# A change to a kernel

A Trainium2 kernel in Tile. Each change is traced through the code before it is run; then its result is given, and at the end why.

## The inputs

From the reference program:

~~~python
kernel_name = 'mk_seq_preln_d1_jaxref_r8_09df77'
_drawn_inputs = setup_inputs
def setup_inputs(seed: int=0):
    np.random.seed(seed)
    _w = jnp.asarray
    def _L0_attn_setup():
        import jax, jax.numpy as jnp
        import numpy as np
        HIDDEN = 512
        HEADS = 32
        D_K = HIDDEN // HEADS
        key = jax.random.key(seed)
        ks = jax.random.split(key, 5)
        scale = 1.0 / np.sqrt(HIDDEN)
        x = jax.random.normal(ks[0], (2, 256, HIDDEN), dtype=jnp.float32)
        w_q = jax.random.uniform(ks[1], (HIDDEN, HIDDEN), jnp.float32, -scale, scale)
        w_k = jax.random.uniform(ks[2], (HIDDEN, HIDDEN), jnp.float32, -scale, scale)
        w_v = jax.random.uniform(ks[3], (HIDDEN, HIDDEN), jnp.float32, -scale, scale)
        w_o = jax.random.uniform(ks[4], (HIDDEN, HIDDEN), jnp.float32, -scale, scale)
        return {'x': x, 'w_q': w_q, 'w_k': w_k, 'w_v': w_v, 'w_o': w_o}
    _L0_attn_in = _L0_attn_setup()
    def _L0_ffn_setup():
        import jax, jax.numpy as jnp
        import numpy as np
        import math
        SQRT7 = math.sqrt(7.0)
        EPS = 1e-05
        def int4_quant(x):
            beta = jnp.mean(jnp.abs(x), axis=-1, keepdims=True)
            x_q = jnp.clip(jnp.round(x * SQRT7 / (beta + EPS)), -8, 7)
            return x_q * (beta * SQRT7) / SQRT7
        def int8_quant(x):
            gamma = jnp.max(jnp.abs(x), axis=-1, keepdims=True)
            x_q = jnp.clip(jnp.round(x * 127.0 / (gamma + EPS)), -128, 127)
            return x_q * gamma / 127.0
        def bitlinear(x, w, scale):
            w_mean = jnp.mean(jnp.abs(w))
            w_q = jnp.clip(jnp.round(w / (w_mean + EPS)), -1.0, 1.0)
            w_eff = w_q * w_mean * scale
            return jnp.einsum('...i,oi->...o', x, w_eff)
        key = jax.random.key(seed)
        ks = jax.random.split(key, 4)
        H, I = (512, 1376)
        B, S = (2, 256)
        x = jax.random.normal(ks[0], (B, S, H), dtype=jnp.float32)
        w_gate = jax.random.uniform(ks[1], (I, H), jnp.float32, -1.0, 1.0) / np.sqrt(H)
        w_up = jax.random.uniform(ks[2], (I, H), jnp.float32, -1.0, 1.0) / np.sqrt(H)
        w_down = jax.random.uniform(ks[3], (H, I), jnp.float32, -1.0, 1.0) / np.sqrt(I)
        ones = jnp.ones((1,), jnp.float32)
        return {'x': x, 'w_gate': w_gate, 'w_up': w_up, 'w_down': w_down, 's_gate': ones, 's_up': ones, 's_down': ones}
    _L0_ffn_in = _L0_ffn_setup()
    _d = {'L0_attn_x': _L0_attn_in['x'], 'L0_attn_w_q': _L0_attn_in['w_q'], 'L0_attn_w_k': _L0_attn_in['w_k'], 'L0_attn_w_v': _L0_attn_in['w_v'], 'L0_attn_w_o': _L0_attn_in['w_o'], 'L0_ffn_w_gate': _L0_ffn_in['w_gate'], 'L0_ffn_w_up': _L0_ffn_in['w_up'], 'L0_ffn_w_down': _L0_ffn_in['w_down'], 'L0_ffn_s_gate': _L0_ffn_in['s_gate'], 'L0_ffn_s_up': _L0_ffn_in['s_up'], 'L0_ffn_s_down': _L0_ffn_in['s_down']}
    _x0 = _d['L0_attn_x']
    _d['L0_attn_x'] = jax.random.normal(jax.random.fold_in(jax.random.key(seed), 1), (2, 1024, 512), dtype=_x0.dtype)
    del _x0
    return _d
def setup_inputs(seed=0):
    import zlib
    import numpy as np
    out = dict(_drawn_inputs(seed))
    spreads = {}
    factors = {}
    for name, (base, spread) in spreads.items():
        noise = np.random.default_rng([zlib.crc32(name.encode()), seed]).standard_normal(out[name].shape)
        drawn = base * np.exp(spread * noise) if base else spread * noise
        out[name] = jnp.asarray(drawn.astype(out[name].dtype))
    for name, factor in factors.items():
        out[name] = (out[name] * factor).astype(out[name].dtype)
    return out
~~~

## The kernel

This version passes the check below.

~~~python
import math
from collections import deque
from contextlib import ExitStack
import concourse.bass as bass
import concourse.tile as tile
from concourse import mybir
from concourse._compat import with_exitstack
from concourse.masks import make_identity
F32 = mybir.dt.float32
F32R = mybir.dt.float32r
BF16 = mybir.dt.bfloat16
FP8 = mybir.dt.float8e4
I32 = mybir.dt.int32
AF = mybir.ActivationFunctionType
ALU = mybir.AluOpType
AX = mybir.AxisListType
PSUM = bass.MemoryType.PSUM
DRAM = bass.MemoryType.DRAM
P = 128
SQRT7 = math.sqrt(7.0)
EPS = 1e-5
MAGIC = 1.5 * 2.0**23
RSQRT_SEED = 0x5F3759DF
SWAP16 = list(range(16, 32)) + list(range(16))
class Fillers:
    def __init__(self):
        self.now = 0
        self.front, self.waiting, self.back = [], deque(), []
        self.done = set()
        self.scores = 0
        self.held = []
        self.kind = "o"
    @staticmethod
    def task(name, gen, after=()):
        return {"name": name, "gen": gen, "after": set(after), "wake": 0, "take": False, "kind": "", "short": False}
    def add(self, name, gen, after=(), back=False):
        (self.back if back else self.waiting).append(self.task(name, gen, after))
    def _bank(self):
        self.held = [x for x in self.held if x[1] is None or x[1] > self.now]
        kinds = [k for k, _ in self.held]
        if "o" not in kinds:
            return "o"
        return "s" if kinds.count("s") < self.scores else ""
    def _ready(self, task):
        if task["wake"] > self.now or not task["after"] <= self.done:
            return False
        return not task["take"] or self._bank()
    def _step(self, task, where):
        if task["take"]:
            task["take"] = False
            task["kind"] = self.kind = self._bank()
            self.held.append((task["kind"], None))
        try:
            what = next(task["gen"])
        except StopIteration:
            where.remove(task)
            self.done.add(task["name"])
            return 0.0
        if what[0] == "pe":
            return what[1]
        if what[0] == "gap":
            task["wake"] = self.now + what[1]
        elif what[0] == "take":
            task["take"] = True
            task["short"] = len(what) > 1
        else:
            task["short"] = False
            self.held.remove((task["kind"], None))
            self.held.append((task["kind"], self.now + 1))
        return 0.0
    def _fill(self, width):
        while self.waiting and len(self.front) < width:
            self.front.append(self.waiting.popleft())
    def run(self, budget, width=5, short=False):
        for task in list(self.back):
            if self._ready(task):
                self._step(task, self.back)
        self._fill(width)
        while budget > 0:
            task = next((t for t in self.front if self._ready(t) and t["short"] >= short), None)
            if task is None:
                break
            budget -= self._step(task, self.front)
            self._fill(width)
        self.now += 1
        return budget
    def turn(self):
        for task in list(self.back):
            if self._ready(task):
                self._step(task, self.back)
        self._fill(6)
        for task in list(self.front):
            while task in self.front and self._ready(task):
                if self._step(task, self.front):
                    break
        self.now += 1
    def ensure(self, *names):
        while not set(names) <= self.done:
            before = self.now
            self.run(1e9)
            assert self.now - before < 2 and self.now < 1e5, names
@with_exitstack
def kernel_body(
    ctx: ExitStack,
    tc: tile.TileContext,
    x: bass.AP,
    wqT: bass.AP,
    wkT: bass.AP,
    wvT: bass.AP,
    woT: bass.AP,
    wgT: bass.AP,
    wuT: bass.AP,
    wdT: bass.AP,
    s_gate: bass.AP,
    s_up: bass.AP,
    s_down: bass.AP,
    out: bass.AP,
):
    nc = tc.nc
    ctx.enter_context(tc.manual_schedule())
    B, S, H = x.shape
    I = wgT.shape[1]
    NT = S // P
    KC = H // P
    NG = H // P
    QB = 512
    NQ = S // QB
    TQ = QB // P
    FC = (I + P - 1) // P
    SCALE = 0.25
    LEAD = 2
    const = ctx.enter_context(tc.tile_pool(name="const", bufs=1))
    sb = ctx.enter_context(tc.tile_pool(name="sb", bufs=1))
    sp = ctx.enter_context(tc.tile_pool(name="sp", bufs=3))
    dram = ctx.enter_context(tc.tile_pool(name="dram", bufs=1, space=DRAM))
    ps_s = ctx.enter_context(tc.tile_pool(name="ps_s", bufs=3, space=PSUM))
    ps_a = ctx.enter_context(tc.tile_pool(name="ps_a", bufs=1, space=PSUM))
    ps_o = ctx.enter_context(tc.tile_pool(name="ps_o", bufs=1, space=PSUM))
    fill = Fillers()
    eye = sb.tile([P, 512], F32, tag="tmp", name="eye", bufs=3)[:, :P]
    make_identity(nc, eye)
    identb = const.tile([P, P], BF16, name="identb")
    nc.vector.tensor_copy(identb, eye)
    identr = const.tile([P, P], F32R, name="identr")
    nc.vector.tensor_copy(identr, eye)
    ident = identr.bitcast(F32)
    onesr = const.tile([P, P], F32R, name="onesr")
    nc.vector.memset(eye, 1.0)
    nc.vector.tensor_copy(onesr, eye)
    ones = onesr.bitcast(F32)
    lowrow = const.tile([P, 1], F32, name="lowrow")
    nc.vector.memset(lowrow, -1.0)
    for i in range(4):
        nc.vector.memset(lowrow[32 * i : 32 * i + 16, :], 0.0)
    second = const.tile([P, 1], I32, name="second")
    nc.vector.memset(second, 1)
    for i in range(4):
        nc.vector.memset(second[32 * i : 32 * i + 16, :], 0)
    negmagic = const.tile([P, 1], F32, name="negmagic")
    nc.vector.memset(negmagic, -MAGIC)
    mcols = [const.tile([P, TQ, P], F32R, name=f"mcols{k}") for k in range(2)]
    vst = [const.tile([P, 2, 4, 4, 32], F32, name=f"vst{k}") for k in range(1)]
    for m in mcols:
        nc.gpsimd.memset(m.bitcast(F32), 0.0)
    for v in vst:
        for s in range(2):
            nc.gpsimd.memset(v[:, s, :, :, 16 * (1 - s) : 16 * (1 - s) + 16], 1.0)
    s_sb = []
    wscale = [const.tile([P, 1], F32, name=f"wscale{m}") for m in range(3)]
    wg = const.tile([P, KC, I], FP8, name="wg")
    wu = const.tile([P, KC, I], FP8, name="wu")
    wd = const.tile([P, FC, H], FP8, name="wd")
    def wide(name):
        return sb.tile([P, 512], F32, tag="wide", name=name, bufs=6)
    def scores_psum(name):
        return ps_s.tile([P, 2, QB], F32, tag="s", name=name)
    def spare(name, dtype=F32, cols=512):
        if fill.kind == "s":
            return ps_s.tile([P, 2 * cols], dtype, tag="s", name=name)[:, :cols]
        return ps_o.tile([P, cols], dtype, tag="o", name=name)
    def inverse_root(dst, var, k, name):
        a = sp.tile([P, k], F32, tag="ra", name=f"ra_{name}")
        t = sp.tile([P, k], F32, tag="rt", name=f"rt_{name}")
        y = sp.tile([P, k], F32, tag="ry", name=f"ry_{name}")
        nc.vector.tensor_scalar(a, var, EPS, None, ALU.add)
        nc.vector.tensor_scalar(
            t.bitcast(I32), a.bitcast(I32), 1, None, ALU.logical_shift_right
        )
        nc.vector.tensor_scalar(
            y.bitcast(I32), t.bitcast(I32), -1, RSQRT_SEED, ALU.mult, ALU.add
        )
        for i in range(3):
            nc.vector.tensor_tensor(t, y, y, ALU.mult)
            nc.vector.scalar_tensor_tensor(t, t, -0.5, a, ALU.mult, ALU.mult)
            nc.vector.scalar_tensor_tensor(dst if i == 2 else y, t, 1.5, y, ALU.add, ALU.mult)
    xnT = {}
    def norm_inputs(b, half, fast):
        if half == 0:
            xnT[b] = sb.tile([P, KC, S], F32, tag="xnT", name=f"xnT{b}")
        tiles = range(4 * half, 4 * half + 4)
        xs = {}
        for t in tiles:
            xs[t] = wide(f"x_{b}_{t}")
            nc.sync.dma_start(xs[t], x[b, t * P : (t + 1) * P, :])
        yield ("gap", 4)
        mv = sp.tile([P, 4, 2], F32, tag="mv1", name=f"mv1_{b}_{half}")
        for i, t in enumerate(tiles):
            st = sp.tile([P, 6], F32, tag="bn", name=f"bn1_{b}_{t}")
            nc.vector.bn_stats(st, xs[t])
            nc.vector.bn_aggr(mv[:, i, :], st)
            yield ("gap", 1)
        r = sp.tile([P, 4], F32, tag="rstd1", name=f"rstd1_{b}_{half}")
        inverse_root(r, mv[:, :, 1], 4, f"1_{b}_{half}")
        yield ("gap", 0)
        for i, t in enumerate(tiles):
            xn = sb.tile([P, H], F32, tag="tmp", name=f"xn_{b}_{t}", bufs=3)
            (nc.vector if fast else nc.gpsimd).tensor_scalar(
                xn, xs[t], mv[:, i, 0:1], r[:, i : i + 1], ALU.subtract, ALU.mult
            )
            yield ("gap", 2)
            yield ("take",)
            ps = spare(f"psx_{b}_{t}")
            for c in range(KC):
                nc.tensor.transpose(ps[:, c * P : (c + 1) * P], xn[:, c * P : (c + 1) * P], ident)
            nc.scalar.copy(
                xnT[b][:, :, t * P : (t + 1) * P], ps.rearrange("p (c t) -> p c t", c=KC)
            )
            yield ("pe", 700.0)
            yield ("give",)
    qD = {
        (b, g, h): dram.tile([2, 8 * 32, QB], F32, name=f"qD_{b}_{g}_{h}")
        for b in range(B)
        for g in range(NG)
        for h in range(NQ)
    }
    kD = {(b, g): dram.tile([8 * 32, S], F32, name=f"kD_{b}_{g}") for b in range(B) for g in range(NG)}
    vD = {
        (b, g, s): dram.tile([P, NT, P], F32, name=f"vD_{b}_{g}_{s}")
        for b in range(B)
        for g in range(NG)
        for s in range(2)
    }
    wt = {}
    def proj_weights(ap, g, name):
        w = sb.tile([P, KC, P], F32, tag="w", name=name, bufs=4)
        nc.sync.dma_start(
            w, ap.rearrange("(c p) e -> p c e", p=P)[:, :, g * P : (g + 1) * P]
        )
        return w
    def project_qk(b, g, which, h):
        if which == 1 and h == 1:
            w = wt.pop((b, g))
        else:
            w = proj_weights((wqT, wkT)[which], g, f"w{'qk'[which]}_{b}_{g}_{h}")
            if which == 1:
                wt[b, g] = w
            yield ("gap", 4)
        yield ("take",)
        name = f"{'qk'[which]}_{b}_{g}_{h}"
        ps = spare(f"ps{name}")
        for c in range(KC):
            nc.tensor.matmul(
                ps, w[:, c, :], xnT[b][:, c, h * QB : (h + 1) * QB], start=(c == 0), stop=(c == KC - 1)
            )
            if c < KC - 1:
                yield ("pe", 860.0)
        hi = sb.tile([P, QB], F32R, tag="hi", name=f"hi_{name}", bufs=2)
        lo = sb.tile([P, QB], F32R, tag="lo", name=f"lo_{name}", bufs=2)
        full = sb.tile([P, QB], F32, tag="full", name=f"full_{name}", bufs=1)
        nc.scalar.copy(full, ps)
        nc.gpsimd.tensor_copy(hi, full)
        nc.gpsimd.tensor_tensor(lo, full, hi.bitcast(F32), ALU.subtract)
        yield ("pe", 860.0)
        yield ("give",)
        yield ("gap", 3)
        for l, part in enumerate((hi, lo)):
            if which == 0:
                dst = qD[b, g, h][l].rearrange("(e a d) q -> a e d q", a=2, d=16)
                for a in range(2):
                    nc.sync.dma_start(dst[a], part.bitcast(F32))
            else:
                dst = kD[b, g].rearrange("(e l d) q -> l e d q", l=2, d=16)[l]
                nc.sync.dma_start(dst[:, :, h * QB : (h + 1) * QB], part.bitcast(F32))
            yield ("gap", 1)
    def doubled(w, s, name):
        d = sb.tile([P, 2, QB], F32, tag="e", name=name, bufs=4)[:, 0, :]
        d = d.rearrange("p (c r a d) -> p c r a d", c=KC, r=4, a=2)
        src = w.rearrange("p c (r s d) -> p c r s d", s=2, d=16)[:, :, :, s, :]
        for a in range(2):
            nc.gpsimd.tensor_copy(d[:, :, :, a, :], src)
        return d.rearrange("p c r a d -> p c (r a d)")
    def first_qk(n, which, h, w):
        b, hq, g, s = steps[n]
        name = f"{'qk'[which]}1_{n}_{h}"
        ps = spare(f"ps{name}")
        for c in range(KC):
            nc.tensor.matmul(
                ps, w[:, c, :], xnT[b][:, c, h * QB : (h + 1) * QB], start=(c == 0), stop=(c == KC - 1)
            )
        if which == 0:
            qst[n] = [sb.tile([P, QB], F32R, tag="qst", name=f"qst_{n}_{l}", bufs=6) for l in range(2)]
            nc.scalar.copy(qst[n][0], ps)
            nc.vector.tensor_tensor(qst[n][1], ps, qst[n][0].bitcast(F32), ALU.subtract)
            return
        if h == 0:
            kst[n] = sb.tile([P, S], F32R, tag="kst", name=f"kst_{n}", bufs=3)
        hi = sb.tile([P, QB], F32R, tag="hi", name=f"hi_{name}", bufs=2)
        nc.scalar.copy(hi, ps)
        nc.vector.scalar_tensor_tensor(
            kst[n][:, h * QB : (h + 1) * QB], hi.bitcast(F32), lowrow, ps, ALU.mult, ALU.add
        )
    def step_k(n):
        b, _, g, s = steps[n]
        return kD[b, g].rearrange("(r s e) q -> s r e q", r=4, s=2)[s]
    def project_v(b, g, half):
        w = proj_weights(wvT, g, f"wv_{b}_{g}_{half}")
        yield ("gap", 4)
        yield ("take",)
        ps = spare(f"psv_{b}_{g}_{half}")
        for i in range(4):
            t = 4 * half + i
            for c in range(KC):
                nc.tensor.matmul(
                    ps[:, i * P : (i + 1) * P],
                    xnT[b][:, c, t * P : (t + 1) * P],
                    w[:, c, :],
                    start=(c == 0),
                    stop=(c == KC - 1),
                )
            if i < 3:
                yield ("pe", 940.0)
        v = vst[0]
        src = ps.rearrange("p (t r s d) -> p t r s d", t=4, r=4, s=2)
        for s in range(2):
            nc.scalar.copy(v[:, s, :, :, 16 * s : 16 * s + 16], src[:, :, :, s, :])
        for s in range(2):
            nc.scalar.dma_start(
                vD[b, g, s][:, 4 * half : 4 * half + 4, :],
                v[:, s].rearrange("p t r e -> p t (r e)"),
            )
        yield ("pe", 940.0)
        yield ("give",)
    steps = [
        (b, h, g, s) for b in range(B) for h in range(NQ) for g in range(NG) for s in range(2)
    ]
    kst, qst, vt = {}, {}, {}
    pm, mrow = {}, {}
    def load_k(n):
        kst[n] = sb.tile([P, S], F32R, tag="kst", name=f"kst_{n}", bufs=3)
        nc.sync.dma_start(kst[n].bitcast(F32), step_k(n))
    def load_q(n):
        b, h, g, s = steps[n]
        qst[n] = []
        for l in range(2):
            q = sb.tile([P, QB], F32R, tag="qst", name=f"qst_{n}_{l}", bufs=6)
            rows = qD[b, g, h][l].rearrange("(r s e) q -> s r e q", r=4, s=2)[s]
            nc.sync.dma_start(q.bitcast(F32), rows)
            qst[n].append(q)
    def load_v(n):
        b, h, g, s = steps[n]
        vt[n] = sb.tile([P, NT, 4, 32], F32, tag="v", name=f"v_{n}", bufs=2)
        nc.sync.dma_start(vt[n].rearrange("p t r e -> p (t r e)"), vD[b, g, s].rearrange("p t e -> p (t e)"))
    def max_scores(n, i):
        kh, t = divmod(i, TQ)
        if i == 0:
            pm[n] = sp.tile([P, TQ, 2, 4], F32, tag="pm", name=f"pm_{n}")
        ps = [scores_psum(f"psm_{n}_{i}_{j}") for j in range(2)]
        for l in range(2):
            for r in range(4):
                rows = slice(32 * r, 32 * r + 32)
                nc.tensor.matmul(
                    ps[r // 2][:, r % 2, :],
                    qst[n][l][rows, t * P : (t + 1) * P],
                    kst[n][rows, kh * QB : (kh + 1) * QB],
                    start=(l == 0),
                    stop=(l == 1),
                )
        for j in range(2):
            nc.vector.tensor_reduce(
                pm[n][:, t, kh, 2 * j : 2 * j + 2], ps[j], AX.X, ALU.max, negate=True
            )
    def max_parts(n):
        m = sp.tile([P, TQ, 4], F32, tag="m", name=f"m_{n}")
        p = pm.pop(n)
        nc.vector.tensor_tensor(m, p[:, :, 0, :], p[:, :, 1, :], ALU.min)
        cols = mcols[n % 2].rearrange("p t (r c) -> p t r c", r=4)
        nc.vector.tensor_copy(cols[:, :, :, 0], m)
        nc.vector.tensor_tensor(cols[:, :, :, 1], m, cols[:, :, :, 0].bitcast(F32), ALU.subtract)
    def max_rows(n):
        yield ("take", "short")
        ps = spare(f"psn_{n}")
        for t in range(TQ):
            nc.tensor.matmul(
                ps[:, t * P : (t + 1) * P], mcols[n % 2][:, t, :], identr, start=True, stop=True
            )
        mrow[n] = sb.tile([P, QB], F32R, tag="mrow", name=f"mrow_{n}", bufs=2)
        nc.scalar.copy(mrow[n], ps)
        yield ("pe", 700.0)
        yield ("give",)
    probs = {}
    def exp_scores(n, i):
        ps = [scores_psum(f"pse_{n}_{i}_{j}") for j in range(2)]
        for l in range(3):
            for r in range(4):
                rows = slice(32 * r, 32 * r + 32)
                if l < 2:
                    left, right = kst[n][rows, i * P : (i + 1) * P], qst[n][l][rows, :]
                else:
                    rows = slice(32 * r, 32 * r + 2)
                    left, right = onesr[rows, :], mrow[n][rows, :]
                nc.tensor.matmul(
                    ps[r // 2][:, r % 2, :], left, right, start=(l == 0), stop=(l == 2)
                )
        probs[n, i] = []
        for j in range(2):
            e = sb.tile([P, 2, QB], F32, tag="e", name=f"e_{n}_{i}_{j}", bufs=4)
            nc.scalar.activation(e, ps[j], AF.Exp, scale=SCALE)
            probs[n, i].append(e)
    acc, po, OT = {}, {}, {}
    def weigh_values(n, i):
        if i == 0:
            acc[n] = ps_a.tile([P, QB], F32, tag="a", name=f"pso_{n}")
        e = probs.pop((n, i))
        for r in range(4):
            nc.tensor.matmul(
                acc[n][32 * r : 32 * r + 32, :],
                vt[n][:, i, r, :],
                e[r // 2][:, r % 2, :],
                start=(i == 0),
                stop=(i == NT - 1),
            )
        if i == NT - 1:
            po[n] = sb.tile([P, QB], F32, tag="po", name=f"po_{n}", bufs=3)
            nc.scalar.copy(po[n], acc[n])
    def normalise(n):
        b, h, g, _ = steps[n]
        p0, p1 = po.pop(n - 1), po.pop(n)
        dD = dram.tile([4, 2, QB], F32, name=f"dD_{n}")
        rD = dram.tile([4, 2, QB], F32, name=f"rD_{n}")
        yield ("gap", 3)
        for s, p in enumerate((p0, p1)):
            nc.sync.dma_start(dD[:, s, :], p[16 * (1 - s) :: 32, :])
        yield ("gap", 3)
        k = 8 * QB // P
        den = sp.tile([P, k], F32, tag="den", name=f"den_{n}", bufs=2)
        nc.sync.dma_start(den, bass.AP(dD.tensor, dD.offset, [[k, P], [1, k]]))
        yield ("gap", 4)
        nc.vector.copy_predicated(p0, second.to_broadcast([P, QB]), p1)
        nc.vector.reciprocal(den, den)
        yield ("gap", 2)
        nc.sync.dma_start(bass.AP(rD.tensor, rD.offset, [[k, P], [1, k]]), den)
        yield ("gap", 3)
        rden = sb.tile([P, QB], F32, tag="rden", name=f"rden_{n}", bufs=1)
        nc.sync.dma_start(
            rden, bass.AP(rD.tensor, rD.offset, [[QB, 8], [0, 16], [1, QB]])
        )
        yield ("gap", 4)
        OT[b, h, g] = sb.tile([P, QB], F32, tag="OT", name=f"OT_{b}_{h}_{g}", bufs=5)
        nc.gpsimd.tensor_tensor(OT[b, h, g], p0, rden, ALU.mult)
    def normalise_last(n):
        b, h, g, _ = steps[n]
        p0, p1 = po.pop(n - 1), po.pop(n)
        den = sb.tile([P, QB], F32, tag="rden", name=f"den_{n}", bufs=1)
        nc.scalar.copy(den, acc.pop(n))
        ot = sb.tile([P, QB], F32, tag="OT", name=f"OT_{b}_{h}_{g}", bufs=5)
        for i in range(TQ):
            cols = slice(i * P, (i + 1) * P)
            nc.vector.copy_predicated(den[:, cols], second.to_broadcast([P, P]), p0[:, cols])
            nc.vector.copy_predicated(p0[:, cols], second.to_broadcast([P, P]), p1[:, cols])
            nc.vector.stream_shuffle(den[:, cols], den[:, cols], SWAP16)
            nc.vector.reciprocal(den[:, cols], den[:, cols])
            nc.vector.tensor_tensor(ot[:, cols], p0[:, cols], den[:, cols], ALU.mult)
        OT[b, h, g] = ot
    wo = []
    def load_wo():
        for g in range(NG):
            t = const.tile([P, H], F32, name=f"wo{g}")
            nc.sync.dma_start(t, woT[g * P : (g + 1) * P, :])
            wo.append(t)
        yield ("gap", 1)
    mats = (
        [
            (ap, [(c, n, P, min(512, I - n)) for c in range(KC) for n in range(0, I, 512)])
            for ap in (wgT, wuT)
        ]
        + [(wdT, [(c, 0, min(P, I - c * P), H) for c in range(FC)])]
    )
    wsum, whalf = {}, {}
    def load_raw(engine, m, i, name):
        ap, parts = mats[m]
        c, n, rows, cols = parts[i]
        t = sb.tile([P, 512], F32, tag=name, name=f"{name}{m}_{c}_{n}", bufs=2)
        engine.dma_start(t[:rows, :cols], ap[c * P : c * P + rows, n : n + cols])
        return t
    def weight_sums():
        for m in range(3):
            wsum[m] = const.tile([P, 12], F32, name=f"wsum{m}")
            nc.gpsimd.memset(wsum[m], 0.0)
        todo = [(m, i) for m in range(3) for i in range(len(mats[m][1]))]
        raw = deque()
        for k in range(len(todo) + 1):
            if k < len(todo):
                raw.append(load_raw(nc.scalar, *todo[k], "raw"))
            if k >= 1:
                m, i = todo[k - 1]
                c, n, rows, cols = mats[m][1][i]
                junk = sb.tile([P, 512], BF16, tag="junk", name=f"junk{m}_{i}", bufs=1)
                nc.scalar.activation(
                    junk[:rows, :cols],
                    raw.popleft()[:rows, :cols],
                    AF.Abs,
                    accum_out=wsum[m][:rows, i : i + 1],
                )
            yield ("gap", 2)
    def weight_means():
        tot = sp.tile([P, 3], F32, tag="wtot", name="wtot")
        for m in range(3):
            nc.vector.tensor_reduce(tot[:, m : m + 1], wsum[m], AX.X, ALU.add)
        yield ("take", "short")
        ps = spare("pswm")
        nc.tensor.matmul(ps[:, 0:3], ones, tot, start=True, stop=True)
        mean = sp.tile([P, 3], F32, tag="wmean", name="wmean")
        nc.vector.tensor_scalar(mean, ps[:, 0:3], 1.0 / (I * H), None, ALU.mult)
        yield ("pe", 200.0)
        yield ("give",)
        for m in range(3):
            nc.vector.tensor_tensor(wscale[m], mean[:, m : m + 1], s_sb[m], ALU.mult)
        h = const.tile([P, 3, 2], F32, name="whalf")
        nc.vector.tensor_scalar(h[:, :, 0], mean, EPS, 0.5, ALU.add, ALU.mult)
        nc.vector.tensor_scalar(h[:, :, 1], h[:, :, 0], -1.0, None, ALU.mult)
        whalf[0] = h
    def weight_quant(m):
        h = whalf[0]
        raw = {}
        parts = mats[m][1]
        raw[0] = load_raw(nc.gpsimd, m, 0, "raws")
        yield ("gap", 2)
        for i, (c, n, rows, cols) in enumerate(parts):
            if i + 1 < len(parts):
                raw[i + 1] = load_raw(nc.gpsimd, m, i + 1, "raws")
            w = raw.pop(i)[:rows, :cols]
            low = sb.tile([P, 512], BF16, tag="low", name=f"low{m}_{i}", bufs=1)[:rows, :cols]
            high = sb.tile([P, 512], BF16, tag="high", name=f"high{m}_{i}", bufs=1)[:rows, :cols]
            nc.gpsimd.tensor_scalar(low, w, h[:rows, m, 1:2], None, ALU.is_lt)
            nc.gpsimd.tensor_scalar(high, w, h[:rows, m, 0:1], None, ALU.is_gt)
            nc.gpsimd.tensor_tensor(
                (wg, wu, wd)[m][:rows, c, n : n + cols], high, low, ALU.subtract, saturate=False
            )
            yield ("gap", 4)
    x2, stat = {}, {}
    def output_proj(b, h, tiles):
        k = f"{b}_{h}_{tiles[0]}"
        w = len(tiles)
        xr = {}
        def residual(i):
            t = h * TQ + i
            xr[i] = wide(f"xr_{b}_{t}")
            nc.sync.dma_start(xr[i], x[b, t * P : (t + 1) * P, :])
        residual(tiles[0])
        mv = sp.tile([P, TQ, 2], F32, tag="mv2", name=f"mv2_{k}", bufs=2)[:, :w, :]
        for j, i in enumerate(tiles):
            if j + 1 < w:
                residual(tiles[j + 1])
            yield ("take",)
            ps = spare(f"psy_{b}_{h}_{i}")
            for g in range(NG):
                while (b, h, g) not in OT:
                    yield ("gap", 1)
                nc.tensor.matmul(
                    ps,
                    OT[b, h, g][:, i * P : (i + 1) * P],
                    wo[g],
                    start=(g == 0),
                    stop=(g == NG - 1),
                )
                if g < NG - 1:
                    yield ("pe", 860.0)
            x2[b, h, i] = sb.tile([P, H], F32, tag="x2", name=f"x2_{b}_{h}_{i}", bufs=6)
            nc.vector.tensor_tensor(x2[b, h, i], ps, xr.pop(i), ALU.add)
            yield ("pe", 860.0)
            yield ("give",)
            st = sp.tile([P, 6], F32, tag="bn", name=f"bn2_{b}_{h}_{i}")
            nc.vector.bn_stats(st, x2[b, h, i])
            nc.vector.bn_aggr(mv[:, j, :], st)
        r, neg, dev, beta, a, c3, cg = (
            sp.tile([P, TQ], F32, tag=tag, name=f"{tag}_{k}", bufs=2)[:, :w]
            for tag in ("rstd2", "neg", "dev", "beta", "a4", "c3", "cg")
        )
        inverse_root(r, mv[:, :, 1], w, f"2_{k}")
        nc.vector.tensor_scalar(neg, mv[:, :, 0], -1.0, None, ALU.mult)
        yield ("gap", 1)
        for j, i in enumerate(tiles):
            junk = sb.tile([P, 512], BF16, tag="junk", name=f"junkx_{b}_{h}_{i}", bufs=1)
            nc.scalar.activation(
                junk, x2[b, h, i], AF.Abs, bias=neg[:, j : j + 1], accum_out=dev[:, j : j + 1]
            )
        yield ("gap", 1)
        nc.vector.scalar_tensor_tensor(beta, dev, 1.0 / H, r, ALU.mult, ALU.mult)
        nc.vector.tensor_scalar(a, beta, EPS, None, ALU.add)
        nc.vector.reciprocal(a, a)
        nc.vector.scalar_tensor_tensor(a, a, SQRT7, r, ALU.mult, ALU.mult)
        nc.vector.tensor_scalar(cg, beta, wscale[0], None, ALU.mult)
        nc.vector.tensor_tensor(cg, cg, cg, ALU.mult)
        nc.vector.scalar_tensor_tensor(c3, beta, wscale[1], cg, ALU.mult, ALU.mult)
        for j, i in enumerate(tiles):
            stat[b, h, i] = (mv[:, j, 0:1], a[:, j : j + 1], c3[:, j : j + 1])
    chunks = [(n, min(512, I - n)) for n in range(0, I, 512)]
    def ffn(b, h, i, last):
        k = f"{b}_{h}_{i}"
        t = h * TQ + i
        order = (b * NQ + h) * TQ + i
        def behind(what, by):
            while order >= by and f"{what}_{order - by}" not in fill.done:
                yield ("gap", 1)
        yield from behind("half", 2)
        mean, a, c3 = stat[b, h, i]
        xt = x2.pop((b, h, i))
        xn = sb.tile([P, H], F32, tag="tmp", name=f"xn2_{k}", bufs=3)
        if last:
            nc.vector.tensor_scalar(xn, xt, mean, a, ALU.subtract, ALU.mult)
        else:
            nc.gpsimd.tensor_scalar(xn, xt, mean, a, ALU.subtract, ALU.mult)
            yield ("gap", 2)
        nc.vector.tensor_scalar(xn, xn, -8.0, 7.0, ALU.max, ALU.min)
        xq = sb.tile([P, H], BF16, tag="xq", name=f"xq_{k}", bufs=1)
        nc.vector.tensor_scalar(xq, xn, MAGIC, -MAGIC, ALU.add, ALU.add)
        yield ("take", "short")
        ps = spare(f"psxq_{k}", BF16, 1024)
        for c in range(KC):
            nc.tensor.transpose(ps[:, c * P : (c + 1) * P], xq[:, c * P : (c + 1) * P], identb)
        xqT = sb.tile([P, KC, P], BF16, tag="xqT", name=f"xqT_{k}", bufs=2)
        nc.scalar.copy(xqT.rearrange("p c t -> p (c t)"), ps[:, : KC * P])
        yield ("pe", 300.0)
        yield ("give",)
        yield ("gap", 1)
        inter = sb.tile([P, I], F32, tag="inter", name=f"inter_{k}", bufs=2)
        g2 = {}
        def product(name, w, n, size):
            ps = spare(name)[:, :size]
            for c in range(KC):
                nc.tensor.matmul(
                    ps, xqT[:, c, :], w[:, c, n : n + size], start=(c == 0), stop=(c == KC - 1)
                )
            return ps
        def gate(j):
            n, size = chunks[j]
            yield ("take",)
            ps = product(f"pg_{k}_{n}", wg, n, size)
            g2[j] = sb.tile([P, 512], F32, tag="g2", name=f"g2_{k}_{n}", bufs=2)[:, :size]
            nc.scalar.activation(g2[j], ps, AF.Relu)
            if last:
                nc.scalar.activation(g2[j], g2[j], AF.Square)
            else:
                nc.gpsimd.tensor_tensor(g2[j], g2[j], g2[j], ALU.mult)
            yield ("pe", 900.0)
            yield ("give",)
        def up(j):
            n, size = chunks[j]
            yield ("take",)
            ps = product(f"pu_{k}_{n}", wu, n, size)
            nc.vector.tensor_tensor(inter[:, n : n + size], ps, g2.pop(j), ALU.mult)
            yield ("pe", 900.0)
            yield ("give",)
        for f, j in ((gate, 0), (gate, 1), (up, 0), (gate, 2), (up, 1), (up, 2)):
            yield from f(j)
        gm, d, f, cd = (
            sp.tile([P, 1], F32, tag=s, name=f"{s}_{k}", bufs=2) for s in ("gm", "d8", "f8", "cd")
        )
        nc.vector.tensor_reduce(gm, inter, AX.X, ALU.max, apply_absolute_value=True)
        nc.vector.tensor_scalar(gm, gm, c3, None, ALU.mult)
        nc.vector.tensor_scalar(d, gm, EPS, None, ALU.add)
        nc.vector.reciprocal(d, d)
        nc.vector.tensor_scalar(f, d, 127.0, c3, ALU.mult, ALU.mult)
        nc.vector.tensor_scalar(cd, gm, 1.0 / 127.0, wscale[2], ALU.mult, ALU.mult)
        nc.vector.tensor_scalar(inter, inter, f, MAGIC, ALU.mult, ALU.add)
        yield ("gap", 1)
        iq = sb.tile([P, I], BF16, tag="iq", name=f"iq_{k}", bufs=2)
        nc.scalar.activation(iq, inter, AF.Identity, bias=negmagic)
        fill.done.add(f"half_{order}")
        yield ("gap", 1)
        yield from behind("out", 1)
        iqT = sb.tile([P, FC, P], BF16, tag="iqT", name=f"iqT_{k}", bufs=1)
        for first, last in ((0, 8), (8, FC)):
            yield ("take", "short")
            ps = spare(f"psiq_{k}_{first}", BF16, 1024)
            for c in range(first, last):
                rows = min(P, I - c * P)
                nc.tensor.transpose(
                    ps[:rows, (c - first) * P : (c - first + 1) * P], iq[:, c * P : c * P + rows], identb
                )
            full = min(last, I // P)
            nc.scalar.copy(
                iqT[:, first:full, :].rearrange("p c t -> p (c t)"), ps[:, : (full - first) * P]
            )
            if full < last:
                rows = I - full * P
                nc.scalar.copy(iqT[:rows, full, :], ps[:rows, (full - first) * P : (last - first) * P])
            yield ("pe", 90.0 * (last - first))
            yield ("give",)
        yield ("gap", 1)
        yield ("take",)
        py = spare(f"py_{k}")
        for c in range(FC):
            rows = min(P, I - c * P)
            nc.tensor.matmul(
                py, iqT[:rows, c, :], wd[:rows, c, :], start=(c == 0), stop=(c == FC - 1)
            )
            if c in (3, 7):
                yield ("pe", 900.0)
        fill.done.add(f"out_{order}")
        y = sb.tile([P, H], F32, tag="tmp", name=f"y_{k}", bufs=3)
        nc.vector.scalar_tensor_tensor(y, py, cd, xt, ALU.mult, ALU.add)
        yield ("pe", 700.0)
        yield ("give",)
        yield ("gap", 2)
        nc.sync.dma_start(out[b, t * P : (t + 1) * P, :], y)
    def now(gen):
        for _ in gen:
            pass
    firsts = [norm_inputs(0, half, True) for half in range(2)]
    for gen in firsts:
        next(gen)
    wk1 = proj_weights(wkT, 0, "wk1")
    wq1 = proj_weights(wqT, 0, "wq1")
    for k, ap in enumerate((s_gate, s_up, s_down)):
        t = const.tile([P, 1], F32, name=f"scale{k}")
        nc.sync.dma_start(t, ap.partition_broadcast(P))
        s_sb.append(t)
    early = [project_v(0, 0, half) for half in range(2)]
    for gen in early:
        next(gen)
    w2 = {(s, k): doubled(w, s, f"w{'qk'[k]}2_{s}") for s in range(2) for k, w in ((1, wk1), (0, wq1))}
    for _ in range(5):
        next(firsts[0])
    fill.kind = "s"
    now(firsts[0])
    for _ in range(5):
        next(firsts[1])
    first_qk(0, 1, 0, w2[0, 1])
    first_qk(0, 0, 0, w2[0, 0])
    fill.kind = "o"
    def first(n, *which):
        for k, h in which:
            yield ("take",)
            first_qk(n, k, h, w2[n, k])
            yield ("pe", 3440.0)
            yield ("give",)
    def keep_keys():
        yield ("gap", 2)
        for n in range(2):
            nc.sync.dma_start(step_k(n), kst[n].bitcast(F32))
    fill.add("ln_0_1", firsts[1])
    fill.add("first_0", first(0, (1, 1)), ["ln_0_1"])
    fill.add("first_1", first(1, (1, 0), (0, 0), (1, 1)), ["first_0"])
    for half in range(2):
        fill.add(f"v_0_0_{half}", early[half], ["ln_0_1"])
    fill.add("k_0_0_1", keep_keys(), ["first_1"])
    fill.done |= {"ln_0_0", "k_0_0_0", "q_0_0_0"}
    for b in range(B):
        if b:
            need = [f"{k}_{b - 1}_{g}_{j}" for g in range(NG) for k in "qv" for j in range(2)]
            for half in range(2):
                fill.add(f"ln_{b}_{half}", norm_inputs(b, half, False), need if half == 0 else [f"ln_{b}_0"])
        have = [f"ln_{b}_{half}" for half in range(2)]
        for g in range(NG):
            if b or g:
                fill.add(f"k_{b}_{g}_0", project_qk(b, g, 1, 0), have)
                fill.add(f"k_{b}_{g}_1", project_qk(b, g, 1, 1), have + [f"k_{b}_{g}_0"])
                fill.add(f"q_{b}_{g}_0", project_qk(b, g, 0, 0), have)
                for half in range(2):
                    fill.add(f"v_{b}_{g}_{half}", project_v(b, g, half), have)
        for g in range(NG):
            fill.add(f"q_{b}_{g}_1", project_qk(b, g, 0, 1), have)
    LE = NT + LEAD
    NSTEP = len(steps)
    fill.add("sums", weight_sums(), ["first_1"], back=True)
    fill.add("wo", load_wo(), ["sums"], back=True)
    fill.add("means", weight_means(), ["sums"], back=True)
    for m in range(3):
        fill.add(f"quant{m}", weight_quant(m), [f"quant{m - 1}"] if m else ["means"], back=True)
    ffns = deque()
    for b in range(B):
        for h in range(NQ):
            last = b == B - 1 and h == NQ - 1
            ready = [f"norm_{b}_{h}_{g}" for g in range(NG - last)] + ["wo"]
            groups = ((0, 1), (2, 3)) if last else (tuple(range(TQ)),)
            for tiles in groups:
                name = f"out_{b}_{h}_{tiles[0]}"
                ffns.append((name, lambda b=b, h=h, tiles=tiles: output_proj(b, h, tiles), ready))
            for tiles in groups:
                for i in tiles:
                    prev = [f"half_{(b * NQ + h) * TQ + i - 1}"] if i and not last else []
                    ffns.append(
                        (
                            f"ffn_{b}_{h}_{i}",
                            lambda b=b, h=h, i=i, last=last: ffn(b, h, i, last),
                            prev + [f"out_{b}_{h}_{tiles[0]}", "quant0", "quant1", "quant2"],
                        )
                    )
    def feed():
        if ffns and set(ffns[0][2]) <= fill.done:
            name, gen, after = ffns.popleft()
            if name.startswith("out"):
                fill.front.insert(0, fill.task(name, gen(), after))
            else:
                fill.waiting.appendleft(fill.task(name, gen(), after))
    SHARE = 1700.0
    left = 0.0
    for T in range(LE + NT * NSTEP + 1):
        ne, ie = divmod(T - LE, NT)
        nm, im = divmod(T, NT)
        nw, iw = divmod(T - LE - 1, NT)
        fill.scores = int(T < LE - 1 or T >= NT * NSTEP)
        if (T + 5) % NT == 0 and 1 < (T + 5) // NT < NSTEP:
            n = (T + 5) // NT
            b, h, g, s = steps[n]
            fill.ensure(f"k_{b}_{g}_0", f"k_{b}_{g}_1", f"q_{b}_{g}_{h}")
            load_k(n)
            load_q(n)
        if (T - 8) % NT == 0 and 0 <= (T - 8) // NT < NSTEP:
            n = (T - 8) // NT
            b, h, g, s = steps[n]
            fill.ensure(f"v_{b}_{g}_0", f"v_{b}_{g}_1")
            load_v(n)
        if T in (TQ, NT):
            fill.ensure(f"first_{T // NT}")
        if im == 0 and 0 < nm <= NSTEP:
            max_parts(nm - 1)
            fill.front.insert(0, fill.task(f"m_{nm - 1}", max_rows(nm - 1)))
        if ie == 0 and 0 <= ne < NSTEP:
            fill.ensure(f"m_{ne}")
        if 0 <= ne < NSTEP:
            exp_scores(ne, ie)
        if 0 <= nw < NSTEP:
            weigh_values(nw, iw)
            if iw == NT - 1 and nw % 2 and nw < NSTEP - 1:
                b, h, g, _ = steps[nw]
                fill.add(f"norm_{b}_{h}_{g}", normalise(nw), back=True)
        feed()
        fill.run(100.0, short=True)
        if nm < NSTEP:
            max_scores(nm, im)
        left = fill.run(min(SHARE + left, SHARE))
    fill.scores = 3
    normalise_last(NSTEP - 1)
    while ffns or fill.front or fill.waiting or fill.back:
        while ffns and set(ffns[0][2]) <= fill.done:
            name, gen, after = ffns.popleft()
            fill.add(name, gen(), after)
        fill.turn()
def kernel(
    L0_attn_x,
    L0_attn_w_q,
    L0_attn_w_k,
    L0_attn_w_v,
    L0_attn_w_o,
    L0_ffn_w_gate,
    L0_ffn_w_up,
    L0_ffn_w_down,
    L0_ffn_s_gate,
    L0_ffn_s_up,
    L0_ffn_s_down,
):
    import numpy as np
    import concourse.bacc as bacc
    from concourse.bass_utils import run_bass_kernel_spmd
    given = {
        "x": L0_attn_x,
        "wqT": np.asarray(L0_attn_w_q).T,
        "wkT": np.asarray(L0_attn_w_k).T,
        "wvT": np.asarray(L0_attn_w_v).T,
        "woT": np.asarray(L0_attn_w_o).T,
        "wgT": np.asarray(L0_ffn_w_gate).T,
        "wuT": np.asarray(L0_ffn_w_up).T,
        "wdT": np.asarray(L0_ffn_w_down).T,
        "s_gate": L0_ffn_s_gate,
        "s_up": L0_ffn_s_up,
        "s_down": L0_ffn_s_down,
    }
    nc = bacc.Bacc("TRN2", target_bir_lowering=False, num_devices=1)
    arrays, args = {}, []
    for name, a in given.items():
        a = np.ascontiguousarray(a)
        arrays[f"in_{name}"] = a
        args.append(
            nc.dram_tensor(f"in_{name}", a.shape, mybir.dt.from_np(a.dtype), kind="ExternalInput").ap()
        )
    shape = arrays["in_x"].shape
    args.append(nc.dram_tensor("out", shape, F32, kind="ExternalOutput").ap())
    with tile.TileContext(nc) as tc:
        kernel_body(tc, *args)
    r = run_bass_kernel_spmd(nc, [arrays], core_ids=[0])
    return r.results[0]["out"]
~~~

## The check

Each version is built for the chip and then run in the instruction-level simulator with its race detector on. The run must end, and the outputs must be finite and agree with the reference within bounds. A version can fail by a data race, a semaphore race, a deadlock, NaN or inf, wrong values, a read of memory that it has not written, or a refusal by the build. The simulator fills memory that was never written with NaN and refuses most reads of bytes that still belong to an earlier tile. Tile gives a tile its slot at its first write; tiles of one tag take their slots in the order in which the code first writes them, while other ready work may be reordered; a deadlock over slots is found when the kernel is built.

## Change 1, to the kernel above

~~~diff
--- before.py
+++ after.py
@@ -225,8 +225,8 @@
             nc.scalar.copy(
                 xnT[b][:, :, t * P : (t + 1) * P], ps.rearrange("p (c t) -> p c t", c=KC)
             )
+            yield ("give",)
             yield ("pe", 700.0)
-            yield ("give",)
     qD = {
         (b, g, h): dram.tile([2, 8 * 32, QB], F32, name=f"qD_{b}_{g}_{h}")
         for b in range(B)
@@ -270,8 +270,8 @@
         nc.scalar.copy(full, ps)
         nc.gpsimd.tensor_copy(hi, full)
         nc.gpsimd.tensor_tensor(lo, full, hi.bitcast(F32), ALU.subtract)
+        yield ("give",)
         yield ("pe", 860.0)
-        yield ("give",)
         yield ("gap", 3)
         for l, part in enumerate((hi, lo)):
             if which == 0:
@@ -338,8 +338,8 @@
                 vD[b, g, s][:, 4 * half : 4 * half + 4, :],
                 v[:, s].rearrange("p t r e -> p t (r e)"),
             )
+        yield ("give",)
         yield ("pe", 940.0)
-        yield ("give",)
     steps = [
         (b, h, g, s) for b in range(B) for h in range(NQ) for g in range(NG) for s in range(2)
     ]
@@ -395,8 +395,8 @@
             )
         mrow[n] = sb.tile([P, QB], F32R, tag="mrow", name=f"mrow_{n}", bufs=2)
         nc.scalar.copy(mrow[n], ps)
+        yield ("give",)
         yield ("pe", 700.0)
-        yield ("give",)
     probs = {}
     def exp_scores(n, i):
         ps = [scores_psum(f"pse_{n}_{i}_{j}") for j in range(2)]
@@ -511,7 +511,7 @@
                     AF.Abs,
                     accum_out=wsum[m][:rows, i : i + 1],
                 )
-            yield ("gap", 2)
+            yield ("gap", 1)
     def weight_means():
         tot = sp.tile([P, 3], F32, tag="wtot", name="wtot")
         for m in range(3):
@@ -521,8 +521,8 @@
         nc.tensor.matmul(ps[:, 0:3], ones, tot, start=True, stop=True)
         mean = sp.tile([P, 3], F32, tag="wmean", name="wmean")
         nc.vector.tensor_scalar(mean, ps[:, 0:3], 1.0 / (I * H), None, ALU.mult)
+        yield ("give",)
         yield ("pe", 200.0)
-        yield ("give",)
         for m in range(3):
             nc.vector.tensor_tensor(wscale[m], mean[:, m : m + 1], s_sb[m], ALU.mult)
         h = const.tile([P, 3, 2], F32, name="whalf")
@@ -546,7 +546,7 @@
             nc.gpsimd.tensor_tensor(
                 (wg, wu, wd)[m][:rows, c, n : n + cols], high, low, ALU.subtract, saturate=False
             )
-            yield ("gap", 4)
+            yield ("gap", 2)
     x2, stat = {}, {}
     def output_proj(b, h, tiles):
         k = f"{b}_{h}_{tiles[0]}"
@@ -557,7 +557,7 @@
             xr[i] = wide(f"xr_{b}_{t}")
             nc.sync.dma_start(xr[i], x[b, t * P : (t + 1) * P, :])
         residual(tiles[0])
-        mv = sp.tile([P, TQ, 2], F32, tag="mv2", name=f"mv2_{k}", bufs=2)[:, :w, :]
+        mv = sp.tile([P, TQ, 2], F32, tag="mv2", name=f"mv2_{k}", bufs=3)[:, :w, :]
         for j, i in enumerate(tiles):
             if j + 1 < w:
                 residual(tiles[j + 1])
@@ -577,13 +577,13 @@
                     yield ("pe", 860.0)
             x2[b, h, i] = sb.tile([P, H], F32, tag="x2", name=f"x2_{b}_{h}_{i}", bufs=6)
             nc.vector.tensor_tensor(x2[b, h, i], ps, xr.pop(i), ALU.add)
+            yield ("give",)
             yield ("pe", 860.0)
-            yield ("give",)
             st = sp.tile([P, 6], F32, tag="bn", name=f"bn2_{b}_{h}_{i}")
             nc.vector.bn_stats(st, x2[b, h, i])
             nc.vector.bn_aggr(mv[:, j, :], st)
         r, neg, dev, beta, a, c3, cg = (
-            sp.tile([P, TQ], F32, tag=tag, name=f"{tag}_{k}", bufs=2)[:, :w]
+            sp.tile([P, TQ], F32, tag=tag, name=f"{tag}_{k}", bufs=3)[:, :w]
             for tag in ("rstd2", "neg", "dev", "beta", "a4", "c3", "cg")
         )
         inverse_root(r, mv[:, :, 1], w, f"2_{k}")
@@ -630,8 +630,8 @@
             nc.tensor.transpose(ps[:, c * P : (c + 1) * P], xq[:, c * P : (c + 1) * P], identb)
         xqT = sb.tile([P, KC, P], BF16, tag="xqT", name=f"xqT_{k}", bufs=2)
         nc.scalar.copy(xqT.rearrange("p c t -> p (c t)"), ps[:, : KC * P])
+        yield ("give",)
         yield ("pe", 300.0)
-        yield ("give",)
         yield ("gap", 1)
         inter = sb.tile([P, I], F32, tag="inter", name=f"inter_{k}", bufs=2)
         g2 = {}
@@ -652,15 +652,15 @@
                 nc.scalar.activation(g2[j], g2[j], AF.Square)
             else:
                 nc.gpsimd.tensor_tensor(g2[j], g2[j], g2[j], ALU.mult)
+            yield ("give",)
             yield ("pe", 900.0)
-            yield ("give",)
         def up(j):
             n, size = chunks[j]
             yield ("take",)
             ps = product(f"pu_{k}_{n}", wu, n, size)
             nc.vector.tensor_tensor(inter[:, n : n + size], ps, g2.pop(j), ALU.mult)
+            yield ("give",)
             yield ("pe", 900.0)
-            yield ("give",)
         for f, j in ((gate, 0), (gate, 1), (up, 0), (gate, 2), (up, 1), (up, 2)):
             yield from f(j)
         gm, d, f, cd = (
@@ -695,8 +695,8 @@
             if full < last:
                 rows = I - full * P
                 nc.scalar.copy(iqT[:rows, full, :], ps[:rows, (full - first) * P : (last - first) * P])
+            yield ("give",)
             yield ("pe", 90.0 * (last - first))
-            yield ("give",)
         yield ("gap", 1)
         yield ("take",)
         py = spare(f"py_{k}")
@@ -710,8 +710,8 @@
         fill.done.add(f"out_{order}")
         y = sb.tile([P, H], F32, tag="tmp", name=f"y_{k}", bufs=3)
         nc.vector.scalar_tensor_tensor(y, py, cd, xt, ALU.mult, ALU.add)
+        yield ("give",)
         yield ("pe", 700.0)
-        yield ("give",)
         yield ("gap", 2)
         nc.sync.dma_start(out[b, t * P : (t + 1) * P, :], y)
     def now(gen):
@@ -743,8 +743,8 @@
         for k, h in which:
             yield ("take",)
             first_qk(n, k, h, w2[n, k])
+            yield ("give",)
             yield ("pe", 3440.0)
-            yield ("give",)
     def keep_keys():
         yield ("gap", 2)
         for n in range(2):
~~~

### Trace

1. Hunks in order.
   - In `norm_inputs`, `project_qk`, `project_v`, `max_rows`, `weight_means`, `output_proj`, `ffn` (psxq, `gate`, `up`, psiq, py) and `first`, `yield ("give",)` moves ahead of the last `("pe", ...)`. This touches spare PSUM tags `o` and `s`.
   - `weight_sums` gap goes 2 to 1 (tags `raw`, `junk`).
   - `weight_quant` gap goes 4 to 2 (`raws`, `low`, `high`).
   - Tag `mv2` and seven statistics tags go from bufs 2 to 3.
   - No operand, shape or engine changes.

2. Does a give now precede a read of its bank? The readers all come earlier, among them `nc.scalar.copy(full, ps)`; both vst copies; `nc.scalar.copy(mrow[n], ps)`; the Relu in `gate`; the product in `up`; both iqT copies; `scalar_tensor_tensor(y, py, ...)`; the residual add; both readers in `first_qk`. After each give `ps` is never named. The next writer of the slot therefore comes after every reader in code, and Tile orders it by the tile's release.

3. Is the `held` bookkeeping still consistent? `self.held.remove((task["kind"], None))` finds the entry appended at the take. The replacement expires at `now + 1`, so no second take gets that bank in the same run. A give returns 0.0, and the pe charge follows. In a short run the give clears `short`, so `max_rows` ends in a later full run; `fill.ensure(f"m_{ne}")` calls `run(1e9)` and finishes it.

4. Faster bank turnover: can three projections be live in `hi`/`lo` (bufs=2)? A run starts with a budget of at most 1700 and steps while any is left, so two 860 chunks.
   - For `q_0_g_1` tasks, let A write at run r. At r+2 A yields its gap of 3 and B takes the bank; B writes at r+4. A is not short, so it steps in full runs only: hi DMA at r+6, lo DMA at r+8. C takes at r+6 and writes at r+8.
   - In run r+8, A stands before C in `front`, so its lo DMA is issued first. The spacing is tight but in order. Work placed ahead of A delays C as well.
   - For k, `k_b_g_1` waits for `k_b_g_0` to finish, so k0 and k1 do not overlap.
   - Inside `ensure` all of a task's last yields fall in one run whichever comes first, so the swap alone changes nothing there.

5. Weights `w`, bufs=4: the old order let B take at r+4, now r+2. Matmuls on older weights are issued sooner relative to the next load, which loosens this tag.

6. `weight_sums`: 35 parts. At trip k the load uses the slot of part k-2, whose Abs was issued at trip k-1. First trip: load only; middle k=17: load 17, Abs 16; last k=35: Abs only. `weight_quant` loads i+1 after the compares of i-1. Both hold for any gap.

7. Earlier quants: 36 runs plus about 76, two runs per T, end near T=70 rather than about 125. The first out starts near T=84 (step 7 weighed at T=74, then 19 runs of `normalise`). Overlap of `tmp` (3): one xn of `ln_1`, one xn2 (the next FFN waits for `half`), one y. That is at most three live.

8. `x2`, bufs=6: the next out reaches the head when `half_2` is done. FFN 0 and 1 stand earlier in `front` and need three takes after their halves, against seven for FFN 2, so FFN 2 and 3 stay live: 2 + 4 = 6. It fits without a spare.

9. Statistics: `out_1_1_0` and `out_1_1_2` can both write while `ffn_1_0_3` still needs its c3. That is three groups; bufs=3 covers them.

10. Can out tasks waiting on OT[1,1,3] hold banks that `m_31` needs? `norm_1_1_2` is added at T=250 and needs 19 runs, ending about T=259, while `ensure` for `m_31` is at T=258. The out enters afterwards. From T=256, `fill.scores` is 1, so one held `s` plus two exp tiles makes three slots.

11. Space, padding each tile to 32 bytes: const 34,816; sb 174,976; sp 2,368 growing by 8 × 32 = 256 to 2,624. Total 212,416 against about 208 KiB, about 212,800, leaving about 400. The Trainium skill's SBUF page gives about 208 KiB usable, so the growth fits.

12. No arithmetic changes, and race ordering remains Tile's. The riskiest new access is the third `hi`/`lo` write at r+8, closed by A's earlier place in `front`; next is the tight `x2` count. Residual risk is a slot deadlock from the shifted schedule. The forecast is a pass.

Verdict before the run: it passes the check (chance of passing: 79 in 100).

### Result

The version deadlocked.

~~~text
DeadlockException: Deadlock detected!
Tile cd_1_1_3_13283 (needed by I-13289, InstTensorScalarPtr from kernel.py::674) is waiting for a slot of tag 'cd' of pool 'sp' (bufs=2); all of that tag's slots are held by cd_1_1_1_13092, cd_1_1_2_13258.
Tile psiq_1_1_2_8_13313 (needed by I-13314, InstMatmult from kernel.py::688) is waiting for a slot of tag 'o' of pool 'ps_o' (bufs=1); all of that tag's slots are held by py_1_1_1_13273.
If the tiles on a line above must be live at the same time, raise bufs= for their tag or give some of them another tag.
  line 890, in kernel: with tile.TileContext(nc) as tc:
~~~

## Trying a fix

Tag `cd` has two slots, and three tiles are live in the tail. `ffn_1_1_3` starts once `half_13` is done, but `cd_1_1_1` lives until FFN 1 writes `y`. One turn issues four matmuls of `py_1_1_1`, FFN 2's `iq`, then FFN 3's statistics, where I-13289 writes `cd_1_1_3`. FFN 1's `y` follows two turns later on the same Vector queue, behind the write that waits for it. So `py_1_1_1` also keeps bank `o` from I-13314; the second line is a consequence. The moved gives set this off: a bank taken in `turn` is held for one turn instead of two, so FFN 3 is no longer slowed by lack of banks. A repair can supply a third `cd` slot; `gm`, `d8` and `f8` die before `half`. Restoring the gives would undo the change.

~~~diff
--- before.py
+++ after.py
@@ -665,5 +665,6 @@
             yield from f(j)
         gm, d, f, cd = (
-            sp.tile([P, 1], F32, tag=s, name=f"{s}_{k}", bufs=2) for s in ("gm", "d8", "f8", "cd")
+            sp.tile([P, 1], F32, tag=s, name=f"{s}_{k}", bufs=3 if s == "cd" else 2)
+            for s in ("gm", "d8", "f8", "cd")
         )
         nc.vector.tensor_reduce(gm, inter, AX.X, ALU.max, apply_absolute_value=True)
~~~

Three slots hold `cd` of FFN 1, 2 and 3, and no fourth FFN follows. I-13289 then proceeds, `y` frees `py_1_1_1`, and the second wait ends. The slot adds 32 bytes, leaving about 380 of the trace's roughly 400. `iqT` stays ordered by `behind("out", 1)`, `inter` and `iq` by `half`. The remaining risk is the space total or a race that the deadlock hid; little code remains after the stuck instruction, so a pass is likely. Chance of passing: 88 in 100.

The patched version passed the check.

The run confirms that a third `cd` slot ends both waits and that no second fault stood behind them; it does not test why banks no longer slow FFN 3. The patch cures the fault for the check, untried on a chip, for one small slot. "`inter` and `iq` by `half`" is wrong for `iq`: `half` precedes its transposes, so only emission order keeps its two slots sufficient, a place to watch. "Held for one turn instead of two" is right for a task that yields one `pe` per bank; `py`, with three, is held for three turns instead of four.

## Why change 1 failed

The settled slot rule decides the case: a slot is freed after its tile's last access, which for `cd` is its last reader. `behind("half", 2)` admits a later tile well before that reader, `scalar_tensor_tensor(y, py, cd, xt, ...)`, is emitted. Before the change, bank holds one turn longer over four banks, with earlier tasks served first, likely kept that tile back until `y` was out; that order was not traced turn by turn.

On a chip. The build stops while the instructions are being ordered, so no program exists and nothing reaches a chip.

The trace in hindsight. No step visited the tags `"gm", "d8", "f8", "cd"`. Step 9 counted the statistics of `output_proj` and stopped there; step 8 followed only `x2`. Step 2 asked whether a give precedes a read of its own bank, but a bank returned sooner also changes which task's Vector instruction is emitted first. Step 12 did name a slot deadlock as the residual risk, but ranked the `hi`/`lo` write and the `x2` count as the tightest places.

The code showed it: `cd` lives from `up(2)` to `y`, while `fill.done.add(f"half_{order}")` comes in between and admits tile order+2. From that half, tile 3 needs about eight turns to its `cd`, while tile 1's `y` can come later because of its wait for `out_` of tile 0.

Step 7's remark that the next FFN waits for `half` does not carry over to the last block: there `prev` is `[]`, and `behind("half", 2)` lets two front halves run together. No step counted the FFN tasks under `turn()`. The patched version adds a slot for `cd` alone.

To carry over. When a change returns a shared bank earlier to hand-ordered tasks, recount every tag whose tile outlives the gate that admits a later task (here `cd` past `half_`), and check that its last reader is still emitted before the write that reuses its slot.
